# A change to a kernel

A Trainium2 kernel in Tile for eight cores. Each change is traced through the code before it is run; then its result is given, and at the end why.

## The inputs

From the reference program:

~~~python
kernel_name = 'mk_macaron_d1_jaxref_r8_3975e0'
_drawn_inputs = setup_float32
def setup_float32(seed: int=0):
    np.random.seed(seed)
    _w = jnp.asarray
    def _L0_attn_setup():
        import jax, jax.numpy as jnp
        import numpy as np
        HEADS = 16
        KV_HEADS = 4
        DIM_HEAD = 128
        DIM = 256
        ROPE_BASE = 10000.0
        def rotate_half(t):
            t1, t2 = jnp.split(t, 2, axis=-1)
            return jnp.concatenate((-t2, t1), axis=-1)
        def apply_rotary(t, cos, sin):
            return t * cos + rotate_half(t) * sin
        key = jax.random.key(0)
        ks = jax.random.split(key, 6)
        b, n = (4, 128)
        s = 1.0 / np.sqrt(DIM)
        x = jax.random.normal(ks[0], (b, n, DIM), dtype=jnp.float32)
        Wq = jax.random.normal(ks[1], (DIM, HEADS * DIM_HEAD), dtype=jnp.float32) * s
        Wk = jax.random.normal(ks[2], (DIM, KV_HEADS * DIM_HEAD), dtype=jnp.float32) * s
        Wv = jax.random.normal(ks[3], (DIM, KV_HEADS * DIM_HEAD), dtype=jnp.float32) * s
        Wo = jax.random.normal(ks[4], (HEADS * DIM_HEAD, DIM), dtype=jnp.float32) * s
        head_scale = 1.0 + 0.02 * jax.random.normal(ks[5], (1, HEADS, 1, 1), dtype=jnp.float32)
        return {'x': x, 'Wq': Wq, 'Wk': Wk, 'Wv': Wv, 'Wo': Wo, 'head_scale': head_scale}
    _L0_attn_in = _L0_attn_setup()
    def _L0_ffn_setup():
        import jax, jax.numpy as jnp
        import numpy as np
        D_MODEL = 256
        D_EXPERT = 1024
        EPS = 1e-08
        def ternary_quant(w):
            scale = jnp.mean(jnp.abs(w)) + EPS
            q = jnp.clip(jnp.round(w / scale), -1.0, 1.0) * scale
            return w + jax.lax.stop_gradient(q - w)
        key = jax.random.key(0)
        k_x, k_up, k_gate, k_down = jax.random.split(key, 4)
        std_in = 1.0 / np.sqrt(D_MODEL)
        std_exp = 1.0 / np.sqrt(D_EXPERT)
        return {'x': jax.random.normal(k_x, (4, 256, D_MODEL), dtype=jnp.float32), 'W_up': jax.random.normal(k_up, (D_EXPERT, D_MODEL), dtype=jnp.float32) * std_in, 'W_gate': jax.random.normal(k_gate, (D_EXPERT, D_MODEL), dtype=jnp.float32) * std_in, 'W_down': jax.random.normal(k_down, (D_MODEL, D_EXPERT), dtype=jnp.float32) * std_exp}
    _L0_ffn_in = _L0_ffn_setup()
    _d = {'L0_attn_x': _L0_attn_in['x'], 'L0_attn_Wq': _L0_attn_in['Wq'], 'L0_attn_Wk': _L0_attn_in['Wk'], 'L0_attn_Wv': _L0_attn_in['Wv'], 'L0_attn_Wo': _L0_attn_in['Wo'], 'L0_attn_head_scale': _L0_attn_in['head_scale'], 'L0_ffn_W_up': _L0_ffn_in['W_up'], 'L0_ffn_W_gate': _L0_ffn_in['W_gate'], 'L0_ffn_W_down': _L0_ffn_in['W_down']}
    _x0 = _d['L0_attn_x']
    _d['L0_attn_x'] = jax.random.normal(jax.random.fold_in(jax.random.key(0), 1), (16, 256, 256), dtype=_x0.dtype)
    del _x0
    return _d
def setup_float32(seed=0):
    import zlib
    import numpy as np
    out = dict(_drawn_inputs(seed))
    spreads = {}
    factors = {}
    for name, (base, spread) in spreads.items():
        noise = np.random.default_rng([zlib.crc32(name.encode()), seed]).standard_normal(out[name].shape)
        drawn = base * np.exp(spread * noise) if base else spread * noise
        out[name] = jnp.asarray(drawn.astype(out[name].dtype))
    for name, factor in factors.items():
        out[name] = (out[name] * factor).astype(out[name].dtype)
    return out
def setup_inputs():
    return {k: jnp.asarray(v).astype(jnp.bfloat16) for k, v in setup_float32(0).items()}
~~~

## The kernel

This version passes the check below.

~~~python
import contextlib
import numpy as np
import concourse.bass as bass
import concourse.tile as tile
from concourse import mybir
from concourse.libnrt import TRN2_NUM_CORES_PER_NODE as NODE
from concourse.libnrt import PhysicalAddress, get_dma_mask_from_physical, logical_to_physical_core_id
BF = mybir.dt.bfloat16
F32 = mybir.dt.float32
ALU = mybir.AluOpType
ACTF = mybir.ActivationFunctionType
AX = mybir.AxisListType
def input_shard_spec():
    return {"L0_attn_x": (("core_a", "core_b", "hbm"), None, None)}
def kernel(tc, ins, outs):
    nc = tc.nc
    x = ins["L0_attn_x"]
    out = outs[0]
    PE, ACT, DVE, POOL, SP = nc.tensor, nc.scalar, nc.vector, nc.gpsimd, nc.sync
    import ml_dtypes
    pos = np.arange(256, dtype=np.float32)
    inv = (1.0 / 10000.0 ** (np.arange(0, 128, 2, dtype=np.float32) / 128.0)).astype(np.float32)
    ang = pos[None, :] * np.concatenate([inv, inv])[:, None]
    cs_np = np.stack([np.cos(ang), np.sin(ang)], axis=1).astype(ml_dtypes.bfloat16)
    cs_d = nc.inline_tensor(np.ascontiguousarray(cs_np), name="rope_cs")
    with (
        tc.sbuf_pool(name="const", bufs=1) as cp,
        tc.sbuf_pool(name="work", bufs=3) as wp,
        tc.psum_pool(name="psum", bufs=8) as pp,
    ):
        scratch, used = [], [0]
        def ps(shape=(128, 512), dt=F32):
            if not scratch:
                return pp.tile(list(shape), dt, tag="ps", name="ps")
            ap = scratch[used[0] % len(scratch)][:]
            used[0] += 1
            if dt is BF:
                ap = ap.bitcast(BF)
            n = int(np.prod(shape[1:]))
            ap = ap[0:shape[0], 0:n]
            if len(shape) == 3:
                ap = ap.rearrange("p (a b) -> p a b", a=shape[1])
            elif len(shape) == 4:
                ap = ap.rearrange("p (a b c) -> p a b c", a=shape[1], b=shape[2])
            return ap
        x_sb = cp.tile([128, 4, 256], BF, name="x_sb")
        wnat = [cp.tile([128, 1024], BF, name=f"wnat{h}") for h in range(2)]
        wraw_g = cp.tile([128, 2, 1024], BF, name="wraw_g")
        wraw_d = cp.tile([128, 8, 256], BF, name="wraw_d")
        wq = cp.tile([128, 2, 2048], BF, name="wq")
        wk = cp.tile([128, 2, 512], BF, name="wk")
        wkn = cp.tile([128, 2, 512], BF, name="wkn")
        wv = cp.tile([128, 2, 512], BF, name="wv")
        wo = cp.tile([128, 16, 256], BF, name="wo")
        hs = cp.tile([128, 16], BF, name="hs")
        cs = cp.tile([128, 2, 256], BF, name="cs")
        ident = cp.tile([128, 128], BF, name="ident_sb")
        xv = x.rearrange("b (t p) d -> p (b t) d", p=128)
        def load_up(eng, h):
            eng.dma_start(out=wnat[h][:].rearrange("p (t d) -> p t d", t=4),
                          in_=ins["L0_ffn_W_up"][h * 512:(h + 1) * 512].rearrange("(t p) d -> p t d", p=128))
        SP.dma_start(out=x_sb[:, 0:2], in_=xv[:, 0:2])
        load_up(SP, 0)
        load_up(ACT, 1)
        SP.dma_start(out=x_sb[:, 2:4], in_=xv[:, 2:4])
        SP.dma_start(out=wraw_g[:], in_=ins["L0_ffn_W_gate"][:, :], transpose=True)
        SP.dma_start(out=wraw_d[:], in_=ins["L0_ffn_W_down"][:, :], transpose=True)
        SP.dma_start(out=cs[:], in_=cs_d[:, :, :])
        SP.dma_start(out=wkn[:], in_=ins["L0_attn_Wk"].rearrange("(t p) d -> p t d", p=128))
        SP.dma_start(out=wv[:], in_=ins["L0_attn_Wv"].rearrange("(t p) d -> p t d", p=128))
        SP.dma_start(out=hs[:], in_=ins["L0_attn_head_scale"].rearrange("a h b c -> a (h b c)").broadcast_to([128, 16]))
        SP.dma_start(out=wo[:], in_=ins["L0_attn_Wo"].rearrange("(t p) d -> p t d", p=128))
        for p in range(2):
            for k in range(2):
                for v in range(2):
                    SP.dma_start(out=wq[:, k, p * 1024:(p + 1) * 1024].rearrange("q (th s f) -> q th s f", th=8, s=2)[:, :, v, :],
                                 in_=ins["L0_attn_Wq"][k * 128:(k + 1) * 128, p * 1024 + v * 512:p * 1024 + (v + 1) * 512].rearrange("q (th f) -> q th f", th=8))
        POOL.memset(ident[:], 0.0)
        POOL.affine_select(out=ident[:], in_=ident[:], pattern=[[-1, 128]], compare_op=ALU.not_equal,
                           fill=1.0, base=0, channel_multiplier=1)
        nhalf = cp.tile([128, 4], F32, name="nhalf")
        POOL.memset(nhalf[:], -0.5)
        ones = cp.tile([128, 128], F32, name="ones")
        DVE.memset(ones[:], 1.0 / 262144.0)
        epsc = cp.tile([128, 1], F32, name="epsc")
        DVE.memset(epsc[:], 1e-8 * 2048.0)
        magic = cp.tile([128, 1], F32, name="magic")
        DVE.memset(magic[:], 192.0)
        one_col = cp.tile([128, 2], BF, name="one_col")
        DVE.memset(one_col[:], 1.0)
        tiny = cp.tile([128, 2], BF, name="tiny")
        DVE.memset(tiny[:], 0.0)
        warm = cp.tile([128, 512], BF, name="warm")
        DVE.memset(warm[:], 0.0)
        vaug = cp.tile([128, 4, 2, 2, 130], BF, name="vaug")
        POOL.memset(vaug[:, :, :, :, 128:130], 1.0)
        every = cp.tile([128, 4, 8, 256], BF, name="every")
        mine = cp.tile([128, 4, 256], BF, name="mine")
        scal = cp.tile([128, 3, 2], F32, name="scal")
        wT = [cp.tile([128, 2, 1024], BF, name="wuT"), cp.tile([128, 2, 1024], BF, name="wgT"),
              cp.tile([128, 8, 256], BF, name="wdT")]
        wacc = [cp.tile([128, 4], F32, name=f"wacc{m}") for m in range(3)]
        wraw = {}
        def w_src(m, h):
            if m == 0:
                return wnat[h][:]
            if m == 1:
                return wraw_g[:, h, :]
            return wraw_d[:, 4 * h:4 * h + 4, :].rearrange("p a b -> p (a b)")
        def w_abs(m, h, col, eng, lo=0, hi=1024):
            w = w_src(m, h)[:, lo:hi]
            if eng is ACT:
                junk = wp.tile([128, 1024], BF, name="junk", tag="osb", bufs=3)
                ACT.activation(junk[:, lo:hi], w, ACTF.Abs, accum_out=wacc[m][:, col:col + 1])
            else:
                DVE.tensor_reduce(wacc[m][:, col:col + 1], w, AX.X, ALU.add, apply_absolute_value=True)
        def w_trans(h):
            pt = ps([128, 2, 512], BF)
            for e in range(4):
                for k in range(2):
                    PE.transpose(pt[:, k, e * 128:(e + 1) * 128], wnat[h][:, e * 256 + k * 128:e * 256 + k * 128 + 128], ident[:])
            wraw[h] = pt
        wmask = {}
        def w_mask(m, h):
            a = wmask[m, h] = wp.tile([128, 1024], BF, name="wmask", tag="pT0_1")
            DVE.tensor_scalar(a[:].bitcast(mybir.dt.uint16), w_src(m, h).bitcast(mybir.dt.uint16), 0x7FFF, None, ALU.bitwise_and)
        def w_sum(m, hs, col):
            tot = ps([128, 1])
            for h in hs:
                for c in range(8):
                    PE.matmul(tot[:], wmask[m, h][:, c * 128:(c + 1) * 128], one_col[:, 0:1],
                              start=h == hs[0] and c == 0, stop=h == hs[-1] and c == 7)
            DVE.tensor_copy(wacc[m][:, col:col + 1], tot[:])
        wtot = {}
        def w_tot(m):
            wtot[m] = ps([128, 1])
            PE.matmul(wtot[m][:], ones[:], epsc[:], start=True, stop=False)
        def w_add(m, cols, last=False):
            for c in cols:
                PE.matmul(wtot[m][:], ones[:], wacc[m][:, c:c + 1], start=False, stop=last and c == cols[-1])
        def w_fin(m):
            DVE.reciprocal(scal[:, m, 1:2], wtot[m][:])
            DVE.tensor_copy(scal[:, m, 0:1], wtot[m][:])
        wz = {}
        def up_round(h, eng, lo=0, hi=512):
            z = wz[0, h, lo] = wp.tile([128, 2, 512], BF, name="zu", tag="oT", bufs=8)
            if eng is ACT:
                ACT.activation(z[:, :, 0:hi - lo], wraw[h][:, :, lo:hi], ACTF.Identity, bias=magic[:], scale=scal[:, 0, 1:2])
            else:
                DVE.tensor_scalar(z[:, :, 0:hi - lo], wraw[h][:, :, lo:hi], scal[:, 0, 1:2], 192.0, ALU.mult, ALU.add)
        def up_clip(h):
            for lo in (0, 256):
                z = wz[0, h, lo][:, :, 0:256]
                DVE.tensor_scalar(z, z, 192.0, 1.0, ALU.subtract, ALU.min)
            for lo in (0, 256):
                DVE.tensor_scalar(wT[0][:, :, h * 512 + lo:h * 512 + lo + 256], wz[0, h, lo][:, :, 0:256], -1.0, None, ALU.max)
        def w_round(m, h, eng):
            z = wz[m, h] = wp.tile([128, 1024], BF, name="z", tag="pT0_0")
            if eng is ACT:
                ACT.activation(z[:], w_src(m, h), ACTF.Identity, bias=magic[:], scale=scal[:, m, 1:2])
            else:
                eng.tensor_scalar(z[:], w_src(m, h), scal[:, m, 1:2], 192.0, ALU.mult, ALU.add)
        def w_clip(m, h):
            z = wz[m, h]
            DVE.tensor_scalar(z[:], z[:], 192.0, 1.0, ALU.subtract, ALU.min)
            dst = wT[1][:, h, :] if m == 1 else wT[2][:, 4 * h:4 * h + 4, :].rearrange("p a b -> p (a b)")
            DVE.tensor_scalar(dst, z[:], -1.0, None, ALU.max)
        cfin = cp.tile([128, 1], F32, name="cfin")
        pow_inst = []
        def ln_s(src, t, st=None):
            if st is None:
                st = wp.tile([128, 2, 6], F32, name="st", bufs=6)
            else:
                st = st[0]
            DVE.bn_stats(st[:, t, :], src[:, t, :])
            if t == 0:
                mv = wp.tile([128, 2, 2], F32, name="mv", bufs=6)
                DVE.bn_aggr(mv[:, 0, :], st[:, 0, :])
                st = (st, mv)
            return st
        def ln_a(src, st=None):
            if st is None:
                st = ln_s(src, 0)
                ln_s(src, 1, st)
            st, mv = st
            DVE.bn_aggr(mv[:, 1, :], st[:, 1, :])
            ve = wp.tile([128, 2], F32, name="ve", bufs=6)
            DVE.tensor_scalar(ve[:], mv[:, :, 1], 1e-5, None, ALU.add)
            rs = wp.tile([128, 2], F32, name="rs", bufs=6)
            pow_inst.append(POOL.tensor_tensor(rs[:], ve[:], nhalf[:, 0:2], ALU.pow))
            return (src, mv, rs)
        def ln_b(s, xn=None):
            src, mv, rs = s
            if xn is None:
                xn = wp.tile([128, 2, 256], BF, name="xn")
            for t in range(2):
                DVE.tensor_scalar(xn[:, t, :], src[:, t, :], mv[:, t, 0:1], rs[:, t:t + 1], ALU.subtract, ALU.mult)
            return xn
        def ln_c(xn, xT=None, eng=None):
            pt = ps([128, 2, 2, 128], BF)
            for t in range(2):
                for k in range(2):
                    PE.transpose(pt[:, k, t, :], xn[:, t, k * 128:(k + 1) * 128], ident[:])
            if xT is None:
                xT = wp.tile([128, 2, 256], BF, name="xT")
            if eng is DVE:
                DVE.tensor_copy(xT[:], pt[:].rearrange("p k t c -> p k (t c)"))
            else:
                ACT.copy(xT[:], pt[:].rearrange("p k t c -> p k (t c)"))
            return xT
        def ffn_up(xT, g, sl):
            pu = ps()
            for e in range(2):
                et = g * 2 + e
                for k in range(2):
                    PE.matmul(pu[:, e * 256:(e + 1) * 256], wT[0][:, k, et * 128:(et + 1) * 128], xT[:, k, :], start=k == 0, stop=k == 1)
            ACT.activation(sl[:, g, :], pu[:], ACTF.Silu, scale=scal[:, 0, 0:1])
        def ffn_gate(xT, g, sl, hT, via_act=False):
            pg = ps()
            for e in range(2):
                et = g * 2 + e
                for k in range(2):
                    PE.matmul(pg[:, e * 256:(e + 1) * 256], wT[1][:, k, et * 128:(et + 1) * 128], xT[:, k, :], start=k == 0, stop=k == 1)
            src = pg
            if via_act:
                src = wp.tile([128, 512], BF, name="gt", bufs=2)
                ACT.copy(src[:], pg[:])
            DVE.tensor_tensor(hT[g][:].rearrange("p a b -> p (a b)"), src[:], sl[:, g, :], ALU.mult)
        def down_mm(hT, t, gs=(0, 1, 2, 3), pd=None):
            if pd is None:
                pd = ps([128, 256])
            es = [g * 2 + e for g in gs for e in range(2)]
            for n, e in enumerate(es):
                PE.matmul(pd[:], hT[e // 2][:, e % 2, t * 128:(t + 1) * 128], wT[2][:, e, :], start=n == 0, stop=n == 7)
            return pd
        def down_add(pd, res, dst):
            DVE.scalar_tensor_tensor(dst, pd[:], cfin[:], res, ALU.mult, ALU.add)
        def ffn_down(hT, res, dst, ts=(0, 1), gs=(0, 1, 2, 3)):
            for t in ts:
                down_add(down_mm(hT, t, gs), res[:, t, :], dst[:, t, :])
        def new_sl():
            return wp.tile([128, 4, 512], BF, name="sl", bufs=2), [wp.tile([128, 2, 256], BF, name=f"hT{g}", bufs=2) for g in range(4)]
        x1a = cp.tile([128, 2, 2, 256], F32, name="x1a")
        x2a = cp.tile([128, 2, 2, 256], F32, name="x2a")
        x1 = [x1a[:, b] for b in range(2)]
        x2 = [x2a[:, b] for b in range(2)]
        xs = [x_sb[:, 2 * b:2 * b + 2, :] for b in range(2)]
        guard_engines = [mybir.EngineType.SP, mybir.EngineType.PE, mybir.EngineType.Activation, mybir.EngineType.DVE, mybir.EngineType.Pool]
        RLO, RHI = 1e-25, 1e25
        stack = contextlib.ExitStack()
        def scale_wo(*qs):
            for q in qs:
                POOL.tensor_tensor(wo[:, q:q + 2, :], wo[:, q:q + 2, :],
                                   hs[:, q:q + 2].unsqueeze(2).broadcast_to([128, 2, 256]), ALU.mult)
        ms_region = tc.manual_schedule(engines={mybir.EngineType.PE, mybir.EngineType.Activation,
                                                mybir.EngineType.DVE, mybir.EngineType.Pool})
        ms_region.__enter__()
        sl0, hT0 = new_sl()
        sl1, hT1 = new_sl()
        ACT.activation(tiny[:], tiny[:], ACTF.Silu)
        def warm_up(n):
            pwarm = ps()
            for _ in range(n):
                PE.matmul(pwarm[:], warm[:, 0:128], warm[:], start=True, stop=True)
        warm_up(6)
        st0 = ln_s(xs[0], 0)
        ln_s(xs[0], 1, st0)
        l0 = ln_a(xs[0], st0)
        w_abs(0, 1, 2, ACT)
        w_abs(0, 0, 0, DVE, 0, 512)
        w_abs(0, 0, 1, ACT, 512, 1024)
        w_trans(1)
        w_tot(0)
        w_add(0, (2, 1, 0), True)
        xn0 = ln_b(l0)
        st1 = ln_s(xs[1], 0)
        xT0 = ln_c(xn0)
        ln_s(xs[1], 1, st1)
        w_fin(0)
        w_trans(0)
        warm_up(3)
        up_round(1, DVE, 0, 256)
        up_round(1, DVE, 256, 512)
        up_round(0, ACT, 0, 256)
        up_round(0, ACT, 256, 512)
        up_clip(1)
        w_abs(1, 0, 0, ACT)
        l1 = ln_a(xs[1], st1)
        up_clip(0)
        ffn_up(xT0, 2, sl0)
        ffn_up(xT0, 3, sl0)
        w_mask(1, 1)
        xn1 = ln_b(l1)
        w_mask(2, 0)
        w_mask(2, 1)
        ffn_up(xT0, 0, sl0)
        w_tot(1)
        w_add(1, (0,))
        w_sum(1, (1,), 1)
        xT1 = ln_c(xn1, eng=DVE)
        ffn_up(xT0, 1, sl0)
        w_add(1, (1,), True)
        w_fin(1)
        w_round(1, 0, DVE)
        w_round(1, 1, POOL)
        w_tot(2)
        w_sum(2, (0, 1), 0)
        w_clip(1, 0)
        ffn_up(xT1, 0, sl1)
        w_add(2, (0,), True)
        w_fin(2)
        w_round(2, 0, DVE)
        w_round(2, 1, POOL)
        ffn_up(xT1, 1, sl1)
        w_clip(1, 1)
        ffn_up(xT1, 2, sl1)
        ffn_up(xT1, 3, sl1)
        DVE.tensor_scalar(cfin[:], scal[:, 1, 0:1], scal[:, 2, 0:1], 0.5, ALU.mult, ALU.mult)
        w_clip(2, 0)
        w_clip(2, 1)
        ffn_gate(xT0, 2, sl0, hT0, True)
        ffn_gate(xT0, 3, sl0, hT0, True)
        ffn_gate(xT0, 0, sl0, hT0, True)
        ffn_gate(xT0, 1, sl0, hT0, True)
        ffn_gate(xT1, 0, sl1, hT1, True)
        for k in range(2):
            for p in range(2):
                for v in range(2):
                    POOL.tensor_copy(wk[:, k, p * 256:(p + 1) * 256].rearrange("q (h s f) -> q h s f", h=2, s=2)[:, :, v, :],
                                     wkn[:, k, p * 256 + v * 128:p * 256 + v * 128 + 128].rearrange("q (h f) -> q h f", h=2))
        scale_wo(0, 2, 4, 6)
        xT = [None, None]
        ffn_down(hT0, xs[0], x1[0], (0,), (2, 3, 0, 1))
        st0 = ln_s(x1[0], 0)
        ffn_down(hT0, xs[0], x1[0], (1,), (2, 3, 0, 1))
        ln_s(x1[0], 1, st0)
        l0 = ln_a(x1[0], st0)
        ffn_gate(xT1, 1, sl1, hT1, True)
        ffn_gate(xT1, 2, sl1, hT1, True)
        ffn_gate(xT1, 3, sl1, hT1, True)
        scale_wo(8, 10, 12, 14)
        xn0 = ln_b(l0)
        ffn_down(hT1, xs[1], x1[1], (0,))
        st1 = ln_s(x1[1], 0)
        xT[0] = ln_c(xn0)
        ffn_down(hT1, xs[1], x1[1], (1,))
        ln_s(x1[1], 1, st1)
        l1 = ln_a(x1[1], st1)
        ms_region.__exit__(None, None, None)
        SC = 1.0 / float(np.sqrt(np.float32(128.0)))
        cosb = cs[:, 0, :].unsqueeze(1).broadcast_to([128, 4, 256])
        sinb = cs[:, 1, :].unsqueeze(1).broadcast_to([128, 4, 256])
        pT0, pT1 = {}, {}
        last_mask, last_exp = [], []
        kr = cp.tile([128, 4, 2, 256], BF, name="kr")
        qr = cp.tile([128, 4, 2, 4, 256], BF, name="qr")
        ri_all = cp.tile([128, 64], F32, name="ri_all")
        osb = {}
        oT = {}
        def k_proj(b):
            ks = wp.tile([128, 2, 2, 256], BF, name="ks", bufs=2)
            for p in range(2):
                pk = ps()
                for half in range(2):
                    for k in range(2):
                        PE.matmul(pk[:, half * 256:(half + 1) * 256], wk[:, k, (2 * p + half) * 128:(2 * p + half + 1) * 128],
                                  xT[b][:, k, :], start=k == 0, stop=k == 1)
                ACT.copy(ks[:, :, p, :], pk[:].rearrange("p (a i) -> p a i", a=2))
            return ks
        def k_rope(b, ks):
            f = lambda a: a.rearrange("p a n i -> p (a n) i")
            mc = wp.tile([128, 2, 2, 256], BF, name="kmc", bufs=2)
            ms = wp.tile([128, 2, 2, 256], BF, name="kms", bufs=2)
            DVE.tensor_tensor(f(mc[:]), f(ks[:]), cosb, ALU.mult)
            DVE.tensor_tensor(f(ms[:]), f(ks[:]), sinb, ALU.mult)
            DVE.tensor_tensor(kr[:, 2 * b:2 * b + 2, 0, :], mc[:, 0], ms[:, 1], ALU.subtract)
            DVE.tensor_tensor(kr[:, 2 * b:2 * b + 2, 1, :], mc[:, 1], ms[:, 0], ALU.add)
        def v_proj(b):
            for jt in range(2):
                pv = ps()
                for k in range(2):
                    PE.matmul(pv[:], xT[b][:, k, jt * 128:(jt + 1) * 128], wv[:, k, :], start=k == 0, stop=k == 1)
                ACT.copy(vaug[:, 2 * b:2 * b + 2, jt, :, 0:128], pv[:].rearrange("p (a v d) -> p a v d", a=2, v=2))
        def q_proj(b, p):
            qs = wp.tile([128, 2, 2, 2, 256], BF, name="qs", bufs=2)
            for g in range(2):
                for half in range(2):
                    pq = ps()
                    for t2 in range(2):
                        t = g * 2 + t2
                        for k in range(2):
                            qc = p * 1024 + (t * 2 + half) * 128
                            PE.matmul(pq[:, t2 * 256:(t2 + 1) * 256], wq[:, k, qc:qc + 128], xT[b][:, k, :], start=k == 0, stop=k == 1)
                    ACT.copy(qs[:, g, half].rearrange("p n i -> p (n i)"), pq[:])
            return qs
        def q_rope(b, p, qs):
            f = lambda a: a.rearrange("p a n i -> p (a n) i")
            qd = qr[:, 2 * b + p]
            mcs, mss = [], []
            for g in range(2):
                mcs.append(wp.tile([128, 2, 2, 256], BF, name=f"qmc{g}", bufs=2))
                mss.append(wp.tile([128, 2, 2, 256], BF, name=f"qms{g}", bufs=2))
            POOL.tensor_tensor(f(mss[1][:]), f(qs[:, 1]), sinb, ALU.mult)
            DVE.tensor_tensor(f(mcs[0][:]), f(qs[:, 0]), cosb, ALU.mult)
            DVE.tensor_tensor(f(mss[0][:]), f(qs[:, 0]), sinb, ALU.mult)
            DVE.tensor_tensor(qd[:, 0, 0:2], mcs[0][:, 0], mss[0][:, 1], ALU.subtract)
            DVE.tensor_tensor(qd[:, 1, 0:2], mcs[0][:, 1], mss[0][:, 0], ALU.add)
            DVE.tensor_tensor(f(mcs[1][:]), f(qs[:, 1]), cosb, ALU.mult)
            DVE.tensor_tensor(qd[:, 0, 2:4], mcs[1][:, 0], mss[1][:, 1], ALU.subtract)
            DVE.tensor_tensor(qd[:, 1, 2:4], mcs[1][:, 1], mss[1][:, 0], ALU.add)
        def scores(b, p):
            for s in range(2):
                pT0[b, p, s] = wp.tile([128, 4, 256], BF, name=f"pT0_{s}", tag=f"pT0_{s}")
                pT1[b, p, s] = wp.tile([128, 4, 128], BF, name=f"pT1_{s}")
            for piece in range(3):
                sc = [ps(), ps()]
                for half in range(2):
                    for s in range(2):
                        r = slice(64 * s, 64 * s + 64)
                        if piece < 2:
                            PE.matmul(sc[s][:].rearrange("p (n i) -> p n i", n=2), kr[r, 2 * b + p, half, 0:128],
                                      qr[r, 2 * b + p, half, 2 * piece:2 * piece + 2, :], start=half == 0, stop=half == 1)
                        else:
                            PE.matmul(sc[s][:].rearrange("p (n i) -> p n i", n=4), kr[r, 2 * b + p, half, 128:256],
                                      qr[r, 2 * b + p, half, :, 128:256], start=half == 0, stop=half == 1)
                for s in range(2):
                    if piece < 2:
                        n = 2
                        dst = pT0[b, p, s][:, 2 * piece:2 * piece + 2, :]
                        m = pT0[b, p, s][:, 2 * piece:2 * piece + 2, 0:128]
                    else:
                        n = 4
                        dst = m = pT1[b, p, s][:]
                    last_exp.append(ACT.activation(dst, sc[s][:].rearrange("p (n i) -> p n i", n=n), ACTF.Exp, scale=SC))
                    last_mask.append(POOL.affine_select(out=m, in_=m, pattern=[[0, n], [1, 128]], compare_op=ALU.is_ge,
                                                        fill=0.0, base=0, channel_multiplier=-1))
        def av(b, p, ss=(0, 1)):
            for s in ss:
                kv = 2 * p + s
                o = osb[b, kv] = wp.tile([128, 8, 128], BF, name="osb", tag="osb", bufs=3)
                for u0, n in ((0, 3), (3, 3), (6, 2)):
                    po = ps([128, 3, 129])
                    for j in range(n):
                        u = u0 + j
                        it, t = u // 4, u % 4
                        PE.matmul(po[:, j, :], pT0[b, p, s][:, t, it * 128:(it + 1) * 128], vaug[:, 2 * b + p, 0, s, 0:129], start=True, stop=it == 0)
                        if it == 1:
                            PE.matmul(po[:, j, :], pT1[b, p, s][:, t, :], vaug[:, 2 * b + p, 1, s, 0:129], start=False, stop=True)
                    ri = ri_all[:, (b * 4 + kv) * 8 + u0:(b * 4 + kv) * 8 + u0 + n]
                    DVE.reciprocal(ri, po[:, 0:n, 128])
                    if u0 == 6:
                        for j in range(n):
                            ACT.activation(o[:, u0 + j, :], po[:, j, 0:128], ACTF.Copy, scale=ri[:, j:j + 1])
                    else:
                        DVE.tensor_tensor(o[:, u0:u0 + n, :], po[:, 0:n, 0:128],
                                          ri.unsqueeze(2).broadcast_to([128, n, 128]), ALU.mult)
        def o_trans_dma(b, p):
            for s in range(2):
                kv = 2 * p + s
                oT[b, kv] = wp.tile([128, 8, 128], BF, name="oT", bufs=8)
                SP.dma_start(out=oT[b, kv][:], in_=osb[b, kv][:].rearrange("p u d -> p (u d)"), transpose=True)
        def o_trans(b, p, ss=(0, 1)):
            for s in ss:
                kv = 2 * p + s
                pt = ps([128, 8, 128], BF)
                for u in range(8):
                    PE.transpose(pt[:, u, :], osb[b, kv][:, u, :], ident[:])
                oT[b, kv] = wp.tile([128, 8, 128], BF, name="oT", bufs=8)
                ACT.copy(oT[b, kv][:], pt[:])
        def w_out(b, its=(0, 1)):
            for it in its:
                pw = ps([128, 256])
                for h in range(16):
                    PE.matmul(pw[:], oT[b, h // 4][:, it * 4 + h % 4, :], wo[:, h, :], start=h == 0, stop=h == 15)
                DVE.tensor_tensor(x2[b][:, it, :], x1[b][:, it, :], pw[:], ALU.add)
        def guard_a():
            m2 = cp.tile([128, 4], F32, name="m2")
            DVE.tensor_reduce(m2[:, 0:1], ri_all[:], AX.X, ALU.max)
            DVE.tensor_reduce(m2[:, 1:2], ri_all[:], AX.X, ALU.min)
            DVE.tensor_scalar(m2[:, 2:3], m2[:, 1:2], RLO, None, ALU.is_lt)
            DVE.scalar_tensor_tensor(m2[:, 3:4], m2[:, 0:1], RHI, m2[:, 2:3], ALU.is_gt, ALU.add)
            return m2
        def guard_b(m2):
            cnt = ps([1, 1])
            PE.matmul(cnt[:], m2[:, 3:4], ones[:, 0:1], start=True, stop=True)
            flag = cp.tile([1, 1], mybir.dt.int32, name="flag")
            DVE.tensor_scalar(flag[:], cnt[:], 0.0, None, ALU.is_gt)
            return flag
        def exact_attention():
            with tc.For_i(0, 2) as b:
                for it in range(2):
                    DVE.tensor_copy(x2a[:, bass.ds(b, 1), it, :], x1a[:, bass.ds(b, 1), it, :])
                with tc.For_i(0, 2) as p, tc.For_i(0, 4) as t:
                    bp = b * 2 + p
                    qe = wp.tile([128, 2, 256], BF, name="qe", bufs=1)
                    ke = wp.tile([128, 2, 256], BF, name="ke", bufs=1)
                    for half in range(2):
                        DVE.tensor_copy(qe[:, half, :], qr[:, bass.ds(bp, 1), half, bass.ds(t, 1), :])
                        DVE.tensor_copy(ke[:, half, :], kr[:, bass.ds(bp, 1), half, :])
                    for s in range(2):
                        r = slice(64 * s, 64 * s + 64)
                        for it in range(2):
                            w = (it + 1) * 128
                            sc = ps([128, 256])
                            for half in range(2):
                                PE.matmul(sc[:, 0:w], qe[r, half, it * 128:(it + 1) * 128],
                                          ke[r, half, 0:w], start=half == 0, stop=half == 1)
                            sf = wp.tile([128, 256], F32, name="sf", bufs=1)
                            DVE.tensor_scalar(sf[:, 0:w], sc[:, 0:w], SC, None, ALU.mult)
                            POOL.affine_select(out=sf[:, w - 128:w], in_=sf[:, w - 128:w], pattern=[[-1, 128]], compare_op=ALU.is_ge,
                                               fill=-3.4e38, base=0, channel_multiplier=1)
                            mx = wp.tile([128, 4], F32, name="mx", bufs=2)
                            DVE.tensor_reduce(mx[:, 0:1], sf[:, 0:w], AX.X, ALU.max)
                            DVE.tensor_scalar(mx[:, 1:2], mx[:, 0:1], -1.0, None, ALU.mult)
                            pe = wp.tile([128, 256], BF, name="pe", bufs=1)
                            ACT.activation(pe[:, 0:w], sf[:, 0:w], ACTF.Exp, bias=mx[:, 1:2], accum_out=mx[:, 2:3])
                            DVE.reciprocal(mx[:, 3:4], mx[:, 2:3])
                            DVE.tensor_scalar(pe[:, 0:w], pe[:, 0:w], mx[:, 3:4], None, ALU.mult)
                            pt = ps([128, 2, 128], BF)
                            for jt in range(it + 1):
                                PE.transpose(pt[:, jt, :], pe[:, jt * 128:(jt + 1) * 128], ident[:])
                            pq = wp.tile([128, 2, 128], BF, name="pq", bufs=1)
                            DVE.tensor_copy(pq[:, 0:it + 1], pt[:, 0:it + 1])
                            po = ps([128, 128])
                            for jt in range(it + 1):
                                PE.matmul(po[:], vaug[:, bass.ds(bp, 1), jt, s, 0:128], pq[:, jt, :], start=jt == 0, stop=jt == it)
                            ob = wp.tile([128, 128], BF, name="ob", bufs=1)
                            ACT.copy(ob[:], po[:])
                            pw = ps([128, 256])
                            PE.matmul(pw[:], ob[:], wo[:, bass.ds(p * 8 + t + 4 * s, 1), :], start=True, stop=True)
                            DVE.tensor_tensor(x2a[:, bass.ds(b, 1), it, :], x2a[:, bass.ds(b, 1), it, :], pw[:], ALU.add)
        ks0 = k_proj(0)
        xn1 = ln_b(l1)
        v_proj(0)
        k_rope(0, ks0)
        q00 = q_proj(0, 0)
        xT[1] = ln_c(xn1)
        q_rope(0, 0, q00)
        q01 = q_proj(0, 1)
        ks1 = k_proj(1)
        q_rope(0, 1, q01)
        v_proj(1)
        q10 = q_proj(1, 0)
        scores(0, 0)
        k_rope(1, ks1)
        scores(0, 1)
        q_rope(1, 0, q10)
        av(0, 0)
        q11 = q_proj(1, 1)
        o_trans_dma(0, 0)
        scores(1, 0)
        q_rope(1, 1, q11)
        av(0, 1)
        o_trans_dma(0, 1)
        scores(1, 1)
        av(1, 0)
        ms_region = tc.manual_schedule(engines={mybir.EngineType.PE, mybir.EngineType.DVE, mybir.EngineType.Activation,
                                                mybir.EngineType.Pool})
        ms_region.__enter__()
        with tc.issue_after(last_exp[-1].ins):
            ACT.activation(tiny[:], tiny[:], ACTF.Silu)
        o_trans_dma(1, 0)
        av(1, 1, (0,))
        w_out(0, (0,))
        st0 = ln_s(x2[0], 0)
        av(1, 1, (1,))
        w_out(0, (1,))
        ln_s(x2[0], 1, st0)
        l0 = ln_a(x2[0], st0)
        o_trans(1, 1)
        xn0 = ln_b(l0)
        m2 = guard_a()
        w_out(1, (0,))
        st1 = ln_s(x2[1], 0)
        xT0 = ln_c(xn0)
        w_out(1, (1,))
        ln_s(x2[1], 1, st1)
        l1 = ln_a(x2[1], st1)
        flag = guard_b(m2)
        cc = stack.enter_context(tc.collective(replica_groups=[list(range(8))], shared_outs=[every[:]], sems=4))
        sl0, hT0 = new_sl()
        def up_gate0(g, xT0):
            ffn_up(xT0, g, sl0)
            ffn_gate(xT0, g, sl0, hT0)
        for g in range(2):
            up_gate0(g, xT0)
        unsafe = nc.values_load(flag[:], engines=guard_engines)
        xn1 = ln_b(l1)
        for g in range(2, 4):
            up_gate0(g, xT0)
        ffn_down(hT0, x2[0], mine[:, 0:2, :], (0,))
        xT1 = ln_c(xn1)
        pd1 = down_mm(hT0, 1)
        with tc.If(unsafe, preferred_fallthrough_block=True):
            scratch.extend([pp.tile([128, 512], F32, tag="ps", name="scratch") for _ in range(3)])
            exact_attention()
            ln_c(ln_b(ln_a(x2[0]), xn0), xT0)
            for g in range(4):
                up_gate0(g, xT0)
            ffn_down(hT0, x2[0], mine[:, 0:2, :], (0,))
            ln_c(ln_b(ln_a(x2[1]), xn1), xT1)
            down_mm(hT0, 1, pd=pd1)
            scratch.clear()
        down_add(pd1, x2[0][:, 1, :], mine[:, 1, :])
        def ffn_tile(t):
            tok = slice(t * 128, (t + 1) * 128)
            hs_ = []
            for g in range(2):
                pu, pg = ps(), ps()
                sl = wp.tile([128, 512], BF, name="slt", tag="gt", bufs=2)
                for w, pd in ((0, pu), (1, pg)):
                    for e in range(4):
                        et = g * 4 + e
                        for k in range(2):
                            PE.matmul(pd[:, e * 128:(e + 1) * 128], wT[w][:, k, et * 128:(et + 1) * 128], xT1[:, k, tok], start=k == 0, stop=k == 1)
                    if w == 0:
                        ACT.activation(sl[:], pu[:], ACTF.Silu, scale=scal[:, 0, 0:1])
                for half in range(2):
                    h = wp.tile([128, 256], BF, name="ht", tag=f"hT{g * 2 + half}", bufs=2)
                    hs_.append(h)
                    DVE.tensor_tensor(h[:], pg[:, half * 256:(half + 1) * 256], sl[:, half * 256:(half + 1) * 256], ALU.mult)
            pd = ps([128, 256])
            for e in range(8):
                PE.matmul(pd[:], hs_[e // 2][:, (e % 2) * 128:(e % 2) * 128 + 128], wT[2][:, e, :], start=e == 0, stop=e == 7)
            DVE.scalar_tensor_tensor(mine[:, 2 + t, :], pd[:], cfin[:], x2[1][:, t, :], ALU.mult, ALU.add)
        ffn_tile(0)
        ffn_tile(1)
        ms_region.__exit__(None, None, None)
        plan = {}
        for par in range(2):
            phys = [logical_to_physical_core_id(lg, par, trn_type="TRN2") for lg in range(NODE)]
            for lg in range(NODE):
                plan[par, phys[lg]] = (lg % 8, phys[lg - lg % 8])
        def popcount(m):
            return bin(m).count("1")
        ov = out.rearrange("(r b) (t p) d -> b t p r d", r=8, t=2)
        for i in range(4):
            ACT.dma_start(out=ov[i // 2, i % 2][:, 0, :], in_=mine[:, i, :])
        if True:
            for arm in tc.SwitchCoreId([mybir.EngineType.Pool, mybir.EngineType.SP], n=2 * NODE):
                par = arm.node_id_4 & 1
                rank, root = plan[par, arm.pa.phys]
                if rank != 0:
                    pa = PhysicalAddress.from_phys(root)
                    mask = get_dma_mask_from_physical(arm.pa.phys, root)
                    for i in range(4):
                        cc.remote_dma(every[:, i, rank, :], mine[:, i, :], remote_sem=cc.sems[i],
                                      pid=pa.pnc, routing_id=pa.rid, dma_engine_mask=mask)
                else:
                    cc.wait_entry_barrier(synchronizes=[])
                    first = [k for k, v in plan.items() if k[0] == par and v[1] == arm.pa.phys and v[0] != 0]
                    inc = sum(popcount(get_dma_mask_from_physical(ph, root)) for _, ph in first)
                    for i in range(4):
                        cc.wait_inc(cc.sems[i], inc, acquire=[every[:, i]])
                        SP.dma_start(out=ov[i // 2, i % 2][:, 1:8, :], in_=every[:, i, 1:8, :])
        stack.close()
~~~

## The check

Each version is built for the chip and then run in the instruction-level simulator with its race detector on. The run must end, and the outputs must be finite and agree with the reference within bounds. A version can fail by a data race, a semaphore race, a deadlock, NaN or inf, wrong values, a read of memory that it has not written, or a refusal by the build. The simulator fills memory that was never written with NaN and refuses most reads of bytes that still belong to an earlier tile. Tile gives a tile its slot at its first write; tiles of one tag take their slots in the order in which the code first writes them, while other ready work may be reordered; a deadlock over slots is found when the kernel is built. The race detector takes semaphore waits and drains, with what follows from them, as order. Queue order serves between TensorE's matmuls and transposes, except in the row-tile case below; on another engine it does not order a compute instruction's write after an earlier compute instruction's read, whatever the distance. It also counts as data races, when nothing orders them, two engines on one PSUM bank and 32-partition quadrant, reads included; two matmuls from different row tiles of one tiling mode into one bank and quadrant; and two Pool instructions in which different Q7 cores both read or both write the same 16 partitions, the cores being counted from each operand's start partition. A wait on an engine's compute instruction covers its earlier compute instructions. Most reads of SBUF or PSUM bytes last written under another tensor's name are refused, padding included.

## Change 1, to the kernel above

~~~diff
--- before.py
+++ after.py
@@ -602,29 +602,39 @@
             down_mm(hT0, 1, pd=pd1)
             scratch.clear()
         down_add(pd1, x2[0][:, 1, :], mine[:, 1, :])
-        def ffn_tile(t):
-            tok = slice(t * 128, (t + 1) * 128)
-            hs_ = []
-            for g in range(2):
-                pu, pg = ps(), ps()
-                sl = wp.tile([128, 512], BF, name="slt", tag="gt", bufs=2)
-                for w, pd in ((0, pu), (1, pg)):
-                    for e in range(4):
-                        et = g * 4 + e
-                        for k in range(2):
-                            PE.matmul(pd[:, e * 128:(e + 1) * 128], wT[w][:, k, et * 128:(et + 1) * 128], xT1[:, k, tok], start=k == 0, stop=k == 1)
-                    if w == 0:
-                        ACT.activation(sl[:], pu[:], ACTF.Silu, scale=scal[:, 0, 0:1])
-                for half in range(2):
-                    h = wp.tile([128, 256], BF, name="ht", tag=f"hT{g * 2 + half}", bufs=2)
-                    hs_.append(h)
-                    DVE.tensor_tensor(h[:], pg[:, half * 256:(half + 1) * 256], sl[:, half * 256:(half + 1) * 256], ALU.mult)
+        tsl, tht, tpu = {}, {}, {}
+        def t_mm(w, t, g):
+            pd = ps()
+            for e in range(4):
+                et = g * 4 + e
+                for k in range(2):
+                    PE.matmul(pd[:, e * 128:(e + 1) * 128], wT[w][:, k, et * 128:(et + 1) * 128], xT1[:, k, t * 128:(t + 1) * 128],
+                              start=k == 0, stop=k == 1)
+            return pd
+        def t_up(t, g):
+            pu = t_mm(0, t, g)
+            tsl[t, g] = wp.tile([128, 512], BF, name="slt", tag=f"hT{g}", bufs=2)
+            ACT.activation(tsl[t, g][:], pu[:], ACTF.Silu, scale=scal[:, 0, 0:1])
+        def t_gate(t, g):
+            pg = t_mm(1, t, g)
+            for half in range(2):
+                h = tht[t, g * 2 + half] = wp.tile([128, 256], BF, name="ht", tag=f"ht{half}", bufs=3)
+                DVE.tensor_tensor(h[:], pg[:, half * 256:(half + 1) * 256], tsl[t, g][:, half * 256:(half + 1) * 256], ALU.mult)
+        def t_down(t):
             pd = ps([128, 256])
             for e in range(8):
-                PE.matmul(pd[:], hs_[e // 2][:, (e % 2) * 128:(e % 2) * 128 + 128], wT[2][:, e, :], start=e == 0, stop=e == 7)
-            DVE.scalar_tensor_tensor(mine[:, 2 + t, :], pd[:], cfin[:], x2[1][:, t, :], ALU.mult, ALU.add)
-        ffn_tile(0)
-        ffn_tile(1)
+                PE.matmul(pd[:], tht[t, e // 2][:, (e % 2) * 128:(e % 2) * 128 + 128], wT[2][:, e, :], start=e == 0, stop=e == 7)
+            down_add(pd, x2[1][:, t, :], mine[:, 2 + t, :])
+        t_up(0, 0)
+        t_gate(0, 0)
+        t_up(0, 1)
+        t_gate(0, 1)
+        t_up(1, 0)
+        t_up(1, 1)
+        t_down(0)
+        t_gate(1, 0)
+        t_gate(1, 1)
+        t_down(1)
         ms_region.__exit__(None, None, None)
         plan = {}
         for par in range(2):
~~~

### Trace

1. The diff, hunk by hunk.
   - `ffn_tile` goes. With it go `slt` under tag `gt` and `ht` under tags `hT0` to `hT3`.
   - `tsl, tht, tpu` are dictionaries; `tpu` is never used.
   - `t_mm` takes a PSUM tile of tag `ps` and runs eight matmuls from `wT[w]` and `xT1`.
   - `t_up` puts a [128, 512] BF tile into tag `hT{g}`, bufs=2, g in 0..1.
   - `t_gate` writes [128, 256] BF tiles into tags `ht0` and `ht1`, bufs=3. Both tags are new in `wp`.
   - `t_down` reads `tht`, writes a `ps` tile and calls `down_add` into `mine[:, 2 + t, :]`.
   - The calls interleave the two token halves.

2. Indices. For g=1, half=0, `t_gate` stores key 2 from `pg` columns 0..255, which are et 4 and 5. `t_down` at e=4 reads `tht[t, 2]` columns 0..127, and at e=5 columns 128..255. For g=0 the keys are 0 and 1, holding et 0..3; for e=7 the key is 3. Every key is written before its `t_down`. The mapping equals the removed one.

3. Does a `ht` slot get overwritten before its read? Tag `ht0` is first written by keys (0,0), (0,2), (1,0), (1,2). The fourth needs the slot of (0,0), last read in `t_down(0)`. That call stands before `t_gate(1, 0)` and `t_gate(1, 1)`, so PE reaches the releasing matmuls without needing the fourth tile. Tag `ht1` runs the same way. No slot cycle.

4. Tag `hT0` holds 2 slots. The `new_sl()` calls give three tiles, in slots 0, 1, 0. `tsl[0, 0]` takes slot 1, whose earlier tile was last read by `ffn_down(hT1, xs[1], ...)`. `tsl[1, 0]` takes slot 0, whose tile was last read by `down_mm(hT0, 1, pd=pd1)` in the If, or by `pd1 = down_mm(hT0, 1)`. Both precede it in the code. Tile size is 512*2 = 1024 B, equal to 2*256*2 = 1024 B, so the slot does not grow. `tsl` is written whole before the DVE multiply reads it.

5. PSUM order on PE: pu00, pg00, pu01, pg01, pu10, pu11, pd, pg10, pg11, pd. That is ten tiles over eight slots. ACT reads the four `pu` in order. DVE follows with mult 00, mult 01, the add for t=0, mult 10, mult 11 and the add for t=1. The ninth tile needs a much earlier one that ACT or DVE has already been able to read, so PE is never waiting on something behind itself. `scratch.clear()` precedes these calls, so `ps()` returns fresh tiles. Each tile fills one 2 KiB bank. `start=k == 0` opens a group only after the preceding one in that bank has ended, so clearing the bits loses no partial sum.

6. Operands. `tht` is BF in SBUF as the stationary operand, `wT[2][:, e, :]` the moving one, output 256 fp32 columns. `t_gate` has one PSUM input and one SBUF input on DVE. `down_add` takes `pd[:]`, `cfin[:]` and fp32 `x2`, as the removed line did. All are legal.

7. Space. The change adds 2 tags * 3 slots * 512 B = 3072 B per partition. Tag `gt` keeps its 2 * 1024 B because `ffn_gate` with `via_act` still uses it, and `hT2` and `hT3` remain for `new_sl`. Nothing is given back. The code uses `bufs=1` and shared tags, so the total is worth forming.

8. Pool `cp`, bytes per partition.
   - x_sb 2048, wnat 4096, wraw_g 4096, wraw_d 4096: 14336.
   - wq 8192, wk 2048, wkn 2048, wv 2048, wo 8192: 22528, running 36864.
   - hs 32, cs 1024, ident 256, nhalf 16, ones 512, four 4-byte columns 16, warm 1024: 2880, running 39744.
   - vaug 4*2*2*130*2 = 4160, every 16384, mine 2048, scal 24: running 62360.
   - wT 12288, wacc 48, cfin 4, x1a 4096, x2a 4096: running 82892.
   - kr 4096, qr 16384, ri_all 256, m2 16, flag 4: running 103648.

9. Pool `wp`, before the change.
   - osb 3*2048, pT0_0 3*2048, pT0_1 3*2048, pT1_0 and pT1_1 2*3*1024: 24576.
   - oT 8*2048 = 16384, running 40960. st 288, mv 96, ve 48, rs 48: running 41440.
   - xn 3072, xT 3072, sl 2*4096, hT0..3 4*2*1024, gt 2048: running 66016.
   - ks 4096, kmc 4096, kms 4096, qs 2*4096: running 86496.
   - qmc0, qmc1, qms0, qms1 at 2*2048 each: 16384, running 102880.
   - qe 1024, ke 1024, sf 1024, mx 32, pe 512, pq 512, ob 256: 4384, running 107264.

10. The sum before the change is 103648 + 107264 = 210912 B. Rounding the small tiles to 32 B adds about 256 B in `cp` and 512 B in `wp`, giving 211680. The Trainium skill's SBUF page gives 224 KiB active per partition less 16 KiB of descriptor scratch, about 208 KiB usable: 212992 B. The passing kernel fits with 1312 B left, or 2080 B unrounded. With the change the total is 213984 B unrounded and 214752 B rounded. Both exceed 212992, by 992 and 1760 B.

11. Could tags share space over time? Both pools are opened in one `with` for the whole kernel, and without `offset=` slots belong to a tag, so `ht0` and `ht1` cannot borrow the idle `qmc` or `oT` bytes. The printed lines offer no release. The exact reserve of the builder is the one number not printed in the code.

12. Weighing. Indices, slot order, PSUM order and operands all close. The two new tags need 3072 B where roughly 1.3 to 2 KiB are free, which holds on every schedule and would be met at allocation, before any simulation. The forecast is a refusal by the build for lack of SBUF space; the remaining doubt is the exact usable limit.

Verdict before the run: the build refuses it (chance of passing: 17 in 100).

### Result

The version was refused by the build.

~~~text
ValueError: Not enough space for pool "work" with 108.25 kb per partition, max_allocated=0 in MemoryType.SB. There was 106.375 kb per partition left
Pool allocated at kernel.py:35
~~~

## Trying a fix

Steps 7 and 10 found it: the 3072 B of tags `ht0` and `ht1` lift pool "work" from 105.25 to 108.25 kb, against 106.375 kb left. The `ht` tiles need existing slots; `pT1_0` and `pT1_1` are idle by then and keep the depth of three.

~~~diff
--- before.py
+++ after.py
@@ -619,5 +619,5 @@
             pg = t_mm(1, t, g)
             for half in range(2):
-                h = tht[t, g * 2 + half] = wp.tile([128, 256], BF, name="ht", tag=f"ht{half}", bufs=3)
+                h = tht[t, g * 2 + half] = wp.tile([128, 256], BF, name="ht", tag=f"pT1_{half}")
                 DVE.tensor_tensor(h[:], pg[:, half * 256:(half + 1) * 256], tsl[t, g][:, half * 256:(half + 1) * 256], ALU.mult)
         def t_down(t):
~~~

The pool returns to 105.25 kb, 1.125 kb under the limit. A `pT1` slot is 1024 B, so a 512 B `ht` tile fits. Four score tiles per tag precede, last read by `av(1, 1)`, and the fourth `ht` tile waits only for `t_down(0)`, which stands before it. Each tile is written whole before its read. The new risk is a hidden slot or PSUM order fault among the reordered calls; none appears on recounting. Chance of passing: 92 in 100.

The patched version passed the check.

The run confirms that moving `ht` into the `pT1_0` and `pT1_1` slots brings the pool under its limit and that nothing else fails the check; the patched version was not run on a chip. The patch cures the fault. It keeps the interleaving and the three `ht` buffers per half, and gives up only the separate tags.

## Why change 1 failed

Without `offset=`, a tag owns its slots for the whole life of its pool, whether or not its tiles are in use. The rule comes from the message together with the code's `bufs` and tags. The rest of the change frees nothing, because `new_sl` and `ffn_gate` still use `hT{g}` and `gt`. Before the change `ffn_tile` was protected by sharing: its `slt` and `ht` tiles took exactly those existing tags and opened none.

On a chip. The build refuses this version, so no program exists and nothing reaches a chip.

The trace in hindsight. The forecast was right. Steps 7 to 10 decided it: new tags against a summed budget.

Step 9's 107264 B plus 512 B of rounding gives 107776 B, which is the size of the pool before the change.

Step 10 is false where it says "fits with 1312 B left, or 2080 B unrounded" and "by 992 and 1760 B": the builder had 1152 B left before the change and was 1920 B over with it. Step 12 repeats it in "roughly 1.3 to 2 KiB are free".

The limit of 212992 B was a guess for this builder. With `const` at 103904 B rounded, the message implies 212832 B, which settles the doubt that steps 11 and 12 left open.

To carry over. When a change gives tiles a new tag in a pool, add tag slots times padded tile bytes to the pool's existing total and compare it with what is left. Placing the tile under an existing tag whose slots are at least as large costs no new bytes. The tile then waits for the last uses, reads or writes, of the slot's earlier tile, so those uses must not wait for the new tile.
